# A change to a kernel

A Trainium2 kernel in raw Bass for eight cores. Each change is traced through the code before it is run; then its result is given, and at the end why.

## The inputs

From the reference program:

~~~python
kernel_name = 'mk_macaron_d1_jaxref_1024_1c3033'
def setup_inputs(seed: int = 0):
    np.random.seed(seed)
    _w = jnp.asarray
    def _L0_attn_setup():
        import jax, jax.numpy as jnp
        import numpy as np
        D_MODEL = 1024
        N_HEADS = 16
        D_HEAD = D_MODEL // N_HEADS
        SEQ = 4096
        BATCH = 1
        key = jax.random.key(seed)
        kx, kq, kk, kv, ko = jax.random.split(key, 5)
        scale = (1.0 / D_MODEL) ** 0.5
        return {'x': jax.random.normal(kx, (BATCH, SEQ, D_MODEL), dtype=jnp.float32), 'W_Q': jax.random.normal(kq, (D_MODEL, D_MODEL), dtype=jnp.float32) * scale, 'W_K': jax.random.normal(kk, (D_MODEL, D_MODEL), dtype=jnp.float32) * scale, 'W_V': jax.random.normal(kv, (D_MODEL, D_MODEL), dtype=jnp.float32) * scale, 'W_o': jax.random.normal(ko, (D_MODEL, D_MODEL), dtype=jnp.float32) * scale}
    _L0_attn_in = _L0_attn_setup()
    def _L0_ffn_setup():
        import jax, jax.numpy as jnp
        import numpy as np
        B, S, D, E = (4, 4096, 1024, 8)
        key = jax.random.key(seed)
        k1, k2, k3, k4, k5 = jax.random.split(key, 5)
        scale = 1.0 / np.sqrt(D)
        return {'x': jax.random.normal(k1, (B, S, D), dtype=jnp.float32), 'Wg': jax.random.normal(k2, (D, D), dtype=jnp.float32) * scale, 'bg': jnp.zeros((D,), dtype=jnp.float32), 'We': jax.random.normal(k3, (E, D, D), dtype=jnp.float32) * scale, 'be': jnp.zeros((E, D), dtype=jnp.float32)}
    _L0_ffn_in = _L0_ffn_setup()
    _d = {
        "L0_attn_x": _L0_attn_in["x"],
        "L0_attn_W_Q": _L0_attn_in["W_Q"],
        "L0_attn_W_K": _L0_attn_in["W_K"],
        "L0_attn_W_V": _L0_attn_in["W_V"],
        "L0_attn_W_o": _L0_attn_in["W_o"],
        "L0_ffn_Wg": _L0_ffn_in["Wg"],
        "L0_ffn_bg": _L0_ffn_in["bg"],
        "L0_ffn_We": _L0_ffn_in["We"],
        "L0_ffn_be": _L0_ffn_in["be"],
    }
    _x0 = _d["L0_attn_x"]
    _d["L0_attn_x"] = jax.random.normal(jax.random.fold_in(jax.random.key(seed), 1), (4, 4096, 1024), dtype=_x0.dtype)
    del _x0
    return _d
~~~

## The kernel

This version passes the check below. Parts that the changes do not touch are left out, as marked.

~~~python
import contextlib
import numpy as np
import concourse.bass as bass
import concourse.mybir as mybir
from concourse.bass_utils import run_bass_kernel_spmd
from concourse.bass_core_rust import IndirectOffsetOnAxis
F32 = mybir.dt.float32
BF16 = mybir.dt.bfloat16
U32 = mybir.dt.uint32
AX = mybir.AxisListType.X
AF = mybir.ActivationFunctionType
ALU = mybir.AluOpType
B, S, D, H, DH, E = 4, 4096, 1024, 16, 64, 8
NT = S // 128
NOWN = NT // 2
EXP_SHIFT = 20.0
LN_EPS = 1e-5
NEG_BIG = -1e30
SKIP = 65536
def build_masks(role):
    k = np.arange(128)[:, None]
    q = np.arange(128)[None, :]
    tri = np.where(k > q, NEG_BIG, 0.0)
    blk = np.full((128, 128), NEG_BIG if role == 0 else 0.0)
    return np.ascontiguousarray(np.concatenate([tri, blk], axis=1).astype(np.float32))
class Program:
    def __init__(self, nc):
        self.nc = nc
        self.parts = []
        self.sems = []
        self.end = nc.alloc_semaphore("phase_end")
        self.clear = nc.alloc_semaphore("phase_clear")
    def sem(self, name):
        s = self.nc.alloc_semaphore(name)
        self.sems.append(s)
        return s
    def phase(self, sp, pe, act, dve, pool):
        self.parts.append((sp, pe, act, dve, pool, self.sems))
        for s in self.sems:
            self.nc.release_semaphore(s)
        self.sems = []
    def run(self, e, which):
        for i, part in enumerate(self.parts):
            part[which](e)
            e.drain().then_inc(self.end, 1)
            e.wait_ge(self.end, 5 * (i + 1))
            if which == 4:
                for s in part[5]:
                    e.sem_clear(s)
                e.drain().then_inc(self.clear, 1)
            e.wait_ge(self.clear, i + 1)
def build_program():
    nc = bass.Bass("TRN2", target_bir_lowering=False)
    def din(name, shape):
        return nc.dram_tensor(name, shape, F32, kind="ExternalInput").ap()
    def scratch(name, shape, dt=F32):
        return nc.dram_tensor(name, shape, dt, kind="Internal").ap()
    x_in = din("x_in", [S, D])
    wg_in = din("wg_in", [D, D])
    bg_b = din("bg_b", [128, D])
    we_rows = din("we_rows", [E * 512, 2 * D])
    be_in = din("be_in", [E, D])
    wq_in = din("wq_in", [D, D])
    wk_in = din("wk_in", [D, D])
    wv_in = din("wv_in", [D, D])
    wo_in = din("wo_in", [D, D])
    mask_in = din("mask_in", [128, 256])
    out_d = nc.dram_tensor("out_d", [NOWN * 128, D], F32, kind="ExternalOutput").ap()
    we_d = scratch("we_d", [E * 512, 4 * D], BF16)
    x1_d = scratch("x1_d", [S, D])
    x2_d = scratch("x2_d", [NOWN * 128, D])
    kh_d = scratch("kh_d", [8, 128, S], BF16)
    kl_d = scratch("kl_d", [8, 128, S], BF16)
    qh_d = scratch("qh_d", [8, 128, NOWN * 128], BF16)
    ql_d = scratch("ql_d", [8, 128, NOWN * 128], BF16)
    v_d = scratch("v_d", [H, 128, NT * 128], BF16)
    def const(name, a):
        return nc.inline_tensor(np.ascontiguousarray(a, dtype=np.float32), name=name).ap()
    ident32 = const("ident32", np.eye(128))
    sconst_c = const("sconst_c", np.stack([np.full(128, LN_EPS), np.full(128, -EXP_SHIFT)], 1))
    ones_c = const("ones_c", np.ones((128, 128)))
    before_c = const("before_c", np.triu(np.ones((128, 128)), 1))
    iota_c_c = const("iota_c_c", np.broadcast_to(np.arange(128), (128, 128)))
    steps_c = const("steps_c", np.broadcast_to(128 * np.arange(48), (128, 48)))
    iota_s_c = const("iota_s_c", np.broadcast_to(np.arange(48), (128, 48)))
    iota_p_c = const("iota_p_c", np.arange(128).reshape(128, 1))
    first32_c = const("first32_c", np.broadcast_to((np.arange(128) % 32 == 0)[:, None], (128, 64)))
    tokno_c = const("tokno_c", np.arange(NT)[None, :] * 128 + np.arange(128)[:, None] + 1)
    A = nc.alloc_sbuf_tensor
    sconst = A("sconst", [128, 2], F32)
    id32 = A("id32", [128, 128], F32)
    maskf = A("maskf", [128, 256], F32)
    maskb = A("maskb", [128, 256], BF16)
    idb = A("idb", [128, 128], BF16)
    first32 = A("first32", [128, 64], F32)
    quarter = A("quarter", [128, 128], BF16)
    bg_sb = A("bg_sb", [128, D], F32)
    ones128 = A("ones128", [128, 128], F32)
    before128 = A("before128", [128, 128], F32)
    iota_c = A("iota_c", [128, 128], F32)
    steps = A("steps", [128, 48], F32)
    iota_s = A("iota_s", [128, 48], F32)
    iota_p = A("iota_p", [128, 1], F32)
    tokno = A("tokno", [128, NT], F32)
    PS = [nc.alloc_psum_tensor(f"ps{i}", [128, 1024], F32) for i in range(4)]
    eps_ap = sconst[:, 0:1]
    shift_ap = sconst[:, 1:2]
    prog = Program(nc)
    def sem(name):
        return prog.sem(name)
    def sems(name, n):
        return [prog.sem(f"{name}{i}") for i in range(n)]
    def pool_sems(name, n):
        return [nc.alloc_semaphore(f"{name}{i}") for i in range(n)]
    def phase_consts():
        s_cst = sem("cst")
        consts = [(id32, ident32), (sconst, sconst_c), (bg_sb, bg_b), (maskf, mask_in),
                  (ones128, ones_c), (before128, before_c), (iota_c, iota_c_c),
                  (steps, steps_c), (iota_s, iota_s_c), (iota_p, iota_p_c), (tokno, tokno_c), (first32, first32_c)]
        def sp(e):
            for sb, src in consts:
                e.dma_start(out=sb[:], in_=src).then_inc(s_cst, 16)
        def dve(e):
            e.wait_ge(s_cst, 16 * len(consts))
            e.tensor_copy(out=idb[:], in_=id32[:])
            e.tensor_copy(out=maskb[:], in_=maskf[:])
            e.memset(quarter[:, 0:32], 1.0)
            e.memset(quarter[:, 32:128], 0.0)
        def none(e):
            pass
        prog.phase(sp, none, none, dve, none)
    def phase_ffn(tag, src_d, dst_d, ntiles, split):
        ntok = ntiles * 128
        nb = ntiles + E - 1
        fs = contextlib.ExitStack()
        def T(name, shape, dt=F32):
            return fs.enter_context(nc.sbuf_tensor(tag + name, shape, dt))
        wg = T("wg", [128, 8 * D])
        we = T("we", [128, 16 * D], BF16)
        beb = T("beb", [128, D])
        xt = [T(f"xt{i}", [128, D]) for i in range(3)]
        xln = [T(f"xln{i}", [128, D]) for i in range(2)]
        xT = [T(f"xT{i}", [128, D]) for i in range(2)]
        lg = [T(f"lg{i}", [128, D]) for i in range(2)]
        exps = T("exps", [128, D], BF16)
        bns = [T(f"bns{i}", [128, 12]) for i in range(2)]
        mv = T("mv", [128, ntiles * 2])
        lnvar = T("lnvar", [128, ntiles])
        sume = T("sume", [128, ntiles])
        rec = T("rec", [128, ntiles])
        mx8 = [T(f"mx8{i}", [128, 8]) for i in range(2)]
        nmx = [T(f"nmx{i}", [128, 1]) for i in range(2)]
        mi8 = [T(f"mi8{i}", [128, 8], U32) for i in range(2)]
        eu = [T(f"eu{i}", [128, 1], U32) for i in range(2)]
        ef = [T(f"ef{i}", [128, 1]) for i in range(2)]
        oh = T("oh", [128, ntiles * 8])
        cnt = T("cnt", [128, (ntiles + 1) * 8])
        val = T("val", [128, ntiles * 4])
        cmp_e = T("cmpe", [128, 8 * ntiles])
        tl = T("tl", [128, 8])
        end = T("end", [128, 8])
        base = T("base", [128, 8])
        place = T("place", [128, ntiles * 8])
        slot = T("slot", [128, ntiles])
        ge = T("ge", [128, ntiles * (nb + 1)])
        toh = T("toh", [128, ntiles * nb])
        sdiv = T("sdiv", [128, ntiles])
        pmod = T("pmod", [128, ntiles])
        cmp_b = T("cmpb", [128, nb * 8])
        eb = T("eb", [128, nb])
        same = T("same", [128, nb])
        bsel = T("bsel", [128, nb])
        wsel = T("wsel", [128, nb])
        bidx = T("bidx", [128, nb], U32)
        widx = [T(f"widx{g}", [128, nb], U32) for g in range(4)]
        poh = [T(f"poh{i}", [128, 128]) for i in range(2)]
        tval = [T(f"tval{i}", [128, nb * 4]) for i in range(2)]
        gidx = T("gidx", [128, nb], U32)
        gfl = T("gfl", [128, nb])
        empty = T("empty", [128, nb])
        sfl = T("sfl", [128, nb])
        sidx = T("sidx", [128, nb], U32)
        stat = T("stat", [128, nb * 4])
        xg = [T(f"xg{i}", [128, D]) for i in range(4)]
# ... lines 185 to 189 left out
        def v3(t, b):
            return t[:].rearrange("p (a b) -> p a b", b=b)
# ... lines 192 to 195 left out
        def g(name):
            return sem(tag + "_" + name)
        s_wg = sems(tag + "_wg", 4)
        s_x = sems(tag + "_x", 3)
# ... lines 200 to 206 left out
        w_hi, w_lo = g("whi"), g("wlo")
        w_out = pool_sems(tag + "_wout", 2) if split else None
        e_xl = g("exl")
        e_xn, e_tp, e_xT, e_mm, e_ad, e_rl, e_fi = [g("e" + n) for n in ("xn", "tp", "xT", "mm", "ad",
                                                                          "rl", "fi")]
        def sp(e):
            def x_load(t):
                if t >= 3:
                    e.wait_ge(s_xn, t - 2)
                e.dma_start(out=xt[t % 3][:], in_=src_d[t * 128:(t + 1) * 128, :]).then_inc(s_x[t % 3], 16)
            def w_load(j):
                if j >= 2:
                    e.wait_ge(w_lo, j - 1)
                e.dma_start(out=wst[j % 2], in_=we_rows[j * 128:(j + 1) * 128, :]).then_inc(w_in[j % 2], 16)
            x_load(0)
            for q in range(4):
                e.dma_start(out=wg[:, q * 2048:(q + 1) * 2048].rearrange("p (c d) -> p c d", c=2),
                            in_=wg_in[q * 256:(q + 1) * 256, :].rearrange(
                                "(c p) d -> p c d", p=128)).then_inc(s_wg[q], 16)
            for t in range(1, ntiles):
                x_load(t)
                if split:
                    w_load(t - 1)
            if split:
                w_load(ntiles - 1)
        def pe(e):
            def gate_transposes(t):
                e.wait_ge(s_xn, t + 1)
                if t >= 2:
                    e.wait_ge(s_xT, t - 1)
                for c in range(8):
                    ins = e.transpose(out=PS[t % 2][:, c * 128:(c + 1) * 128],
                                      in_=xln[t % 2][:, c * 128:(c + 1) * 128], identity=id32[:])
                ins.then_inc(s_tp, 1)
# ... lines 241 to 253 left out
            def route():
                e.wait_ge(s_c, ntiles + 1)
                e.wait_ge(s_xT, ntiles)
                e.matmul(PS[0][:, 512:520], ones128[:], cnt3[:, ntiles, :], start=True, stop=True)
                e.matmul(PS[0][:, 0:ntiles * 8], before128[:], oh[:], start=True, stop=False)
                e.matmul(PS[0][:, 0:ntiles * 8], ones128[:], cnt[:, 0:ntiles * 8], start=False,
                         stop=True).then_inc(s_rt, 1)
                for t in range(ntiles):
                    e.wait_ge(s_po, t + 1)
                    e.wait_ge(s_tv, t + 1)
                    e.matmul(PS[1][:, 0:nb * 4], poh[t % 2][:], tval[t % 2][:], start=(t == 0),
                             stop=(t == ntiles - 1)).then_inc(s_om, 1)
            def tile_transposes(s):
                e.wait_ge(e_xn, s + 1)
                if s == 0:
                    e.wait_ge(s_ro, 1)
                if s == 1:
                    e.wait_ge(s_gi, 1)
                if s >= 2:
                    e.wait_ge(e_xl, s - 1)
                for c in range(8):
                    ins = e.transpose(out=PS[s % 2][:, c * 128:(c + 1) * 128],
                                      in_=xe[s % 2][:, c * 128:(c + 1) * 128], identity=id32[:])
                ins.then_inc(e_tp, 1)
# ... lines 278 to 307 left out
        def act(e):
            def deviation(t):
                e.wait_ge(s_ag, t + 1)
                e.activation(out=lnvar[:, t:t + 1], in_=mv[:, 2 * t + 1:2 * t + 2], func=AF.Ln,
                             bias=eps_ap).then_inc(s_lv, 1)
                e.wait_ge(s_lv, t + 1)
                e.activation(out=val3[:, t, 3:4], in_=lnvar[:, t:t + 1], func=AF.Exp,
                             scale=-0.5).then_inc(s_rs, 1)
            def gate_copy(t):
                e.wait_ge(s_tp, t + 1)
                if t >= 2:
                    e.wait_ge(s_gm, t - 1)
                e.activation(out=xT[t % 2][:], in_=PS[t % 2][:], func=AF.Copy).then_inc(s_xT, 1)
            def gate_exp(t):
                e.wait_ge(s_ng, t + 1)
                if t >= 1:
                    e.wait_ge(s_se, t)
                e.activation(out=exps[:], in_=lg[t % 2][:], func=AF.Exp, bias=nmx[t % 2][:],
                             accum_out=sume[:, t:t + 1]).then_inc(s_se, 1)
            def tile_copy(s):
                e.wait_ge(e_tp, s + 1)
                if s >= 2:
                    e.wait_ge(e_mm, 4 * (s - 1))
                e.activation(out=eh[s % 2][:], in_=PS[s % 2][:], func=AF.Copy).then_inc(e_xT, 1)
            def tile_relu(s):
                e.wait_ge(e_ad, s + 1)
                if s >= 2:
                    e.wait_ge(e_sc[s % 2], 16 * (s // 2))
                e.activation(out=ho[s % 2][:], in_=PS[2 + s % 2][:], func=AF.Relu,
                             scale=stat3[:, s, 1:2]).then_inc(e_rl, 1)
            def weight_high(j):
                e.wait_ge(w_in[j % 2], 16 * (j // 2 + 1))
                if j >= 2:
                    e.wait_ge(w_out[j % 2], 16 * (j // 2))
                e.activation(out=wpt[j % 2][:, 0:2048], in_=wst[j % 2], func=AF.Copy).then_inc(w_hi, 1)
            deviation(0)
            deviation(1)
            gate_copy(0)
            for t in range(ntiles):
                if t + 2 < ntiles:
                    deviation(t + 2)
                if t + 1 < ntiles:
                    gate_copy(t + 1)
                if split:
                    weight_high(t)
                gate_exp(t)
            tile_copy(0)
            for s in range(nb):
                if s + 1 < nb:
                    tile_copy(s + 1)
                tile_relu(s)
        def dve(e):
# ... lines 360 to 374 left out
            def gate_choice(t):
# ... lines 376 to 397 left out
                e.wait_ge(s_ef, t + 1)
                e.tensor_single_scalar(out=oh3[:, t, :], in_=iota_s[:, 0:8], scalar=ef[b][:],
                                       op=ALU.is_equal).then_inc(s_oh, 1)
                e.wait_ge(s_oh, t + 1)
                e.wait_ge(s_c, t + 1)
                e.tensor_add(out=cnt3[:, t + 1, :], in0=cnt3[:, t, :], in1=oh3[:, t, :]).then_inc(s_c, 1)
            def route():
                e.wait_ge(s_se, ntiles)
                e.tensor_copy(out=val3[:, :, 0], in_=tokno[:, 0:ntiles])
                e.tensor_copy(out=val3[:, :, 2], in_=mv3[:, :, 0])
                e.reciprocal(out=rec[:], in_=sume[:]).then_inc(s_ro, 1)
                e.wait_ge(s_rt, 1)
                e.tensor_tensor(out=v3(cmp_e, ntiles),
                                in0=PS[0][:, 512:520].unsqueeze(2).broadcast_to([128, 8, ntiles]),
                                in1=steps[:, 0:ntiles].unsqueeze(1).broadcast_to([128, 8, ntiles]),
                                op=ALU.is_gt).then_inc(s_ro, 1)
                e.wait_ge(s_ro, 2)
                e.tensor_scalar_mul(out=val3[:, :, 1], in0=rec[:], scalar1=0.5)
                e.tensor_reduce(out=tl[:], in_=v3(cmp_e, ntiles), axis=AX, op=ALU.add).then_inc(s_ro, 1)
                e.wait_ge(s_ro, 3)
                e.tensor_tensor_scan(out=end[:], data0=tl[:], data1=tl[:], initial=0.0, op0=ALU.add,
                                     op1=ALU.bypass).then_inc(s_ro, 1)
                e.wait_ge(s_ro, 4)
                e.tensor_tensor(out=v3(cmp_b, 8), in0=end[:].unsqueeze(1).broadcast_to([128, nb, 8]),
                                in1=iota_s[:, 0:nb].unsqueeze(2).broadcast_to([128, nb, 8]), op=ALU.is_le)
                e.tensor_sub(out=base[:], in0=end[:], in1=tl[:]).then_inc(s_ro, 1)
                e.wait_ge(s_ro, 5)
# ... lines 425 to 435 left out
                e.tensor_copy(out=bidx[:], in_=bsel[:])
                e.tensor_scalar(out=wsel[:], in0=bsel[:], scalar1=512.0, scalar2=iota_p[:, 0:1],
                                op0=ALU.mult, op1=ALU.add).then_inc(s_ro, 1)
                e.wait_ge(s_ro, 10)
# ... lines 440 to 442 left out
                e.scalar_tensor_tensor(out=v3(place, 8),
                                       in0=base[:].unsqueeze(1).broadcast_to([128, ntiles, 8]),
                                       scalar=128.0,
                                       in1=PS[0][:, 0:ntiles * 8].rearrange("p (a b) -> p a b", b=8),
# ... lines 447 to 452 left out
                e.tensor_tensor(out=ge3[:, :, 0:nb + 1],
                                in0=slot[:].unsqueeze(2).broadcast_to([128, ntiles, nb + 1]),
                                in1=steps[:, 0:nb + 1].unsqueeze(1).broadcast_to([128, ntiles, nb + 1]),
                                op=ALU.is_ge).then_inc(s_ro, 1)
                e.wait_ge(s_ro, 14)
# ... lines 458 to 463 left out
                for t in range(ntiles):
# ... lines 465 to 468 left out
                    e.tensor_tensor(out=v3(tval[t % 2], 4),
                                    in0=toh3[:, t, :].unsqueeze(2).broadcast_to([128, nb, 4]),
                                    in1=val3[:, t, :].unsqueeze(1).broadcast_to([128, nb, 4]),
                                    op=ALU.mult).then_inc(s_tv, 1)
                e.wait_ge(s_om, ntiles)
# ... lines 474 to 487 left out
            def tile_norm(s):
                e.wait_ge(e_x[s % 4], 16 * (s // 4 + 1))
                if s >= 2:
                    e.wait_ge(e_tp, s - 1)
                e.tensor_scalar(out=xe[s % 2][:], in0=xg[s % 4][:], scalar1=stat3[:, s, 2:3],
                                scalar2=stat3[:, s, 3:4], op0=ALU.subtract,
                                op1=ALU.mult).then_inc(e_xn, 1)
            def weight_low(j):
                e.wait_ge(w_hi, j + 1)
                e.tensor_sub(out=wpt[j % 2][:, 2048:4096], in0=wst[j % 2],
                             in1=wpt[j % 2][:, 0:2048]).then_inc(w_lo, 1)
            def tile_low(s):
                e.wait_ge(e_xT, s + 1)
                if s >= 2:
                    e.wait_ge(e_mm, 4 * (s - 1))
                e.tensor_sub(out=el[s % 2][:], in0=PS[s % 2][:], in1=eh[s % 2][:]).then_inc(e_xl, 1)
            def tile_sum(s):
                e.wait_ge(e_mm, 4 * (s + 1))
                e.wait_ge(e_b, 16 * (s + 1))
                e.tensor_add(out=PS[2 + s % 2][:], in0=PS[2 + s % 2][:], in1=beb[:]).then_inc(e_ad, 1)
                e.wait_ge(e_rl, s + 1)
                e.tensor_add(out=ho[s % 2][:], in0=ho[s % 2][:], in1=xg[s % 4][:]).then_inc(e_fi, 1)
# ... lines 510 to 528 left out
        def pool(e):
            def weights(s, q):
                if s >= 1:
                    e.wait_ge(e_mm, 4 * (s - 1) + q + 1)
                    e.wait_ge(e_w[q], 16 * s)
                e.indirect_dma_start(
                    out=we[:, q * 4096:(q + 1) * 4096], out_offset=None, in_=we_d,
                    in_offset=IndirectOffsetOnAxis(ap=widx[q][:, s:s + 1], axis=0),
                    bounds_check=last_row, oob_is_err=False).then_inc(e_w[q], 16)
            def bias(s):
                if s >= 1:
                    e.wait_ge(e_ad, s)
                e.indirect_dma_start(
                    out=beb[:], out_offset=None, in_=be_in,
                    in_offset=IndirectOffsetOnAxis(ap=bidx[:, s:s + 1], axis=0),
                    bounds_check=last_bias, oob_is_err=False).then_inc(e_b, 16)
            def rows(s):
                if s >= 4:
                    e.wait_ge(e_fi, s - 3)
                e.indirect_dma_start(
                    out=xg[s % 4][:], out_offset=None, in_=src_d,
                    in_offset=IndirectOffsetOnAxis(ap=gidx[:, s:s + 1], axis=0)).then_inc(e_x[s % 4], 16)
            def results(s):
                e.wait_ge(e_fi, s + 1)
                e.indirect_dma_start(
                    out=dst_d, out_offset=IndirectOffsetOnAxis(ap=sidx[:, s:s + 1], axis=0),
                    in_=ho[s % 2][:], in_offset=None, bounds_check=last_token,
                    oob_is_err=False).then_inc(e_sc[s % 2], 16)
            last_row, last_bias, last_token = [e.to_reg(n - 1) for n in (E * 512, E, ntok)]
# ... lines 558 to 587 left out
    def phase_kvq():
        fs = contextlib.ExitStack()
        def T(name, shape, dt=F32):
            return fs.enter_context(nc.sbuf_tensor("b" + name, shape, dt))
# ... lines 592 to 610 left out
        vb4 = vb[:].rearrange("p (h i c) -> p h i c", h=H, i=4)
        b_st, b_wh, b_wl = sems("b_st", 3), sem("b_wh"), sem("b_wl")
        b_x = sems("b_x", 3)
        b_bn, b_ag, b_lv, b_rs, b_xn = [sem("b_" + n) for n in ("bn", "ag", "lv", "rs", "xn")]
        b_tp, b_xh, b_xl = sem("b_tp"), sem("b_xh"), sem("b_xl")
        b_vm, b_vh, b_vl = sem("b_vm"), sem("b_vh"), sem("b_vl")
        b_om, b_oh, b_ol = sem("b_om"), sem("b_oh"), sem("b_ol")
        b_vs, b_ks, b_qs = pool_sems("b_store", 3)
        def sp(e):
            def x_load(t):
                if t >= 3:
                    e.wait_ge(b_xn, t - 2)
                e.dma_start(out=xt[t % 3][:], in_=x1_d[t * 128:(t + 1) * 128, :]).then_inc(b_x[t % 3], 16)
            for t in range(3):
                x_load(t)
            for j, (w, q) in enumerate(chunks):
                if j == 3:
                    x_load(3)
                if j >= 3:
                    e.wait_ge(b_wl, j - 2)
                e.dma_start(out=stage[:, (j % 3) * 2048:(j % 3) * 2048 + 2048].rearrange(
                                "p (c d) -> p c d", c=2),
                            in_=wsrc[w][q * 256:(q + 1) * 256, :].rearrange(
                                "(c p) d -> p c d", p=128)).then_inc(b_st[j % 3], 16)
            for t in range(4, NT):
                x_load(t)
        def pe(e):
            def transposes(t):
                e.wait_ge(b_xn, t + 1)
                if t >= 1:
                    e.wait_ge(b_xl, t)
                for c in range(8):
                    ins = e.transpose(out=PS[0][:, c * 128:(c + 1) * 128],
                                      in_=xln[t % 2][:, c * 128:(c + 1) * 128], identity=id32[:])
                ins.then_inc(b_tp, 1)
# ... lines 646 to 692 left out
        def act(e):
            def weight(j):
                w, q = chunks[j]
                e.wait_ge(b_st[j % 3], 16 * (j // 3 + 1))
                e.activation(out=wh[w][:, q * 2048:(q + 1) * 2048],
                             in_=stage[:, (j % 3) * 2048:(j % 3) * 2048 + 2048],
                             func=AF.Copy).then_inc(b_wh, 1)
            def deviation(t):
                e.wait_ge(b_ag, t + 1)
                e.activation(out=lnvar[:, t:t + 1], in_=mv[:, 2 * t + 1:2 * t + 2], func=AF.Ln,
                             bias=eps_ap).then_inc(b_lv, 1)
                e.wait_ge(b_lv, t + 1)
                e.activation(out=rs[:, t:t + 1], in_=lnvar[:, t:t + 1], func=AF.Exp,
                             scale=-0.5).then_inc(b_rs, 1)
            def x_high(t):
                g, i = t // 4, t % 4
                e.wait_ge(b_tp, t + 1)
                if g >= 2:
                    e.wait_ge(b_om, 16 * (g - 1))
                e.activation(out=xh[g % 2][:, i * 1024:(i + 1) * 1024], in_=PS[0][:],
                             func=AF.Copy).then_inc(b_xh, 1)
            def v_high(t):
                g, i = t // 4, t % 4
                e.wait_ge(b_vm, t + 1)
                if i == 0 and g >= 1:
                    e.wait_ge(b_vs, 16 * g)
                e.activation(out=vb4[:, :, i, 0:64],
                             in_=PS[1 + t % 2][:].rearrange("p (h c) -> p h c", c=64),
                             func=AF.Copy).then_inc(b_vh, 1)
            def out_high(g, c8, own):
                n = g * 16 + c8 + 8 * own
                e.wait_ge(b_om, n + 1)
                if c8 == 0 and g >= 1:
                    e.wait_ge(b_qs if own else b_ks, 32 * g)
                width = 256 if own else 512
                buf = qbh if own else kbh
                e.activation(out=buf[:, c8 * width:(c8 + 1) * width],
                             in_=PS[3][:, (n % 2) * 512:(n % 2) * 512 + width],
                             func=AF.Copy).then_inc(b_oh, 1)
            deviation(0)
            deviation(1)
# ... lines 734 to 758 left out
            def weight(j):
                w, q = chunks[j]
                e.wait_ge(b_wh, j + 1)
                cols = slice(q * 2048, (q + 1) * 2048)
                e.tensor_sub(out=wl[w][:, cols], in0=stage[:, (j % 3) * 2048:(j % 3) * 2048 + 2048],
                             in1=wh[w][:, cols]).then_inc(b_wl, 1)
# ... lines 765 to 778 left out
            def x_low(t):
                g, i = t // 4, t % 4
                e.wait_ge(b_xh, t + 1)
                if g >= 2:
                    e.wait_ge(b_om, 16 * (g - 1))
                cols = slice(i * 1024, (i + 1) * 1024)
                e.tensor_sub(out=xl[g % 2][:, cols], in0=PS[0][:], in1=xh[g % 2][:, cols]).then_inc(b_xl, 1)
            def v_low(t):
                i = t % 4
                e.wait_ge(b_vh, t + 1)
                e.tensor_sub(out=vb4[:, :, i, 64:128],
                             in0=PS[1 + t % 2][:].rearrange("p (h c) -> p h c", c=64),
                             in1=vb4[:, :, i, 0:64]).then_inc(b_vl, 1)
            def out_low(g, c8, own):
                n = g * 16 + c8 + 8 * own
                e.wait_ge(b_oh, n + 1)
                if c8 == 0 and g >= 1:
                    e.wait_ge(b_qs if own else b_ks, 32 * g)
                width = 256 if own else 512
                hi, lo = (qbh, qbl) if own else (kbh, kbl)
                cols = slice(c8 * width, (c8 + 1) * width)
                e.tensor_sub(out=lo[:, cols], in0=PS[3][:, (n % 2) * 512:(n % 2) * 512 + width],
                             in1=hi[:, cols]).then_inc(b_ol, 1)
            norm(0)
            norm(1)
            for t in range(4):
                x_low(t)
                weight(t)
                if t + 2 < 4:
                    norm(t + 2)
            for g in range(ng):
                for i in range(4):
                    if g == 0:
                        weight(4 + 2 * i)
                        weight(5 + 2 * i)
                    if i == 3 and g + 1 < ng:
                        norm(4 * (g + 1))
                    v_low(4 * g + i)
                for c8 in range(8):
                    if c8 % 2 == 1 and g + 1 < ng:
                        t = 4 * (g + 1) + c8 // 2
                        if c8 < 7:
                            norm(t + 1)
                        out_low(g, c8, 0)
                        x_low(t)
                    else:
                        out_low(g, c8, 0)
                for c8 in range(8):
                    out_low(g, c8, 1)
        def pool(e):
            for g in range(ng):
                e.wait_ge(b_vl, 4 * (g + 1))
                e.dma_start(out=v_d[:, :, g * 512:(g + 1) * 512].rearrange("h p c -> p h c"),
                            in_=vb[:].rearrange("p (h c) -> p h c", h=H)).then_inc(b_vs, 16)
                e.wait_ge(b_ol, 16 * g + 8)
                for src, dst in ((kbh, kh_d), (kbl, kl_d)):
                    e.dma_start(out=dst[:, :, g * 512:(g + 1) * 512].rearrange("c p t -> p c t"),
                                in_=src.rearrange("p (c t) -> p c t", c=8)).then_inc(b_ks, 16)
                e.wait_ge(b_ol, 16 * g + 16)
                for src, dst in ((qbh, qh_d), (qbl, ql_d)):
                    e.dma_start(out=dst[:, :, g * 256:(g + 1) * 256].rearrange("c p t -> p c t"),
                                in_=src.rearrange("p (c t) -> p c t", c=8)).then_inc(b_qs, 16)
            e.wait_ge(b_vs, 16 * ng)
            e.wait_ge(b_ks, 32 * ng)
            e.wait_ge(b_qs, 32 * ng)
        prog.phase(sp, pe, act, dve, pool)
    def phase_attention(attT, wo_sb):
        fs = contextlib.ExitStack()
        def T(name, shape, dt=F32):
            return fs.enter_context(nc.sbuf_tensor("a" + name, shape, dt))
        NQ = NOWN * 128
        k2 = [T(f"k2{i}", [128, S], BF16) for i in range(2)]
        qh = [T(f"qh{i}", [128, NQ], BF16) for i in range(2)]
        ql = [T(f"ql{i}", [128, NQ], BF16) for i in range(2)]
        v2 = [T(f"v2{i}", [128, NT * 128], BF16) for i in range(2)]
        p32 = [T(f"p32{i}", [128, 1024]) for i in range(3)]
        ph = [T(f"ph{i}", [128, 1024], BF16) for i in range(6)]
        pl = [T(f"pl{i}", [128, 1024], BF16) for i in range(6)]
        ssum = T("ssum", [128, 512])
        lnr = T("lnr", [64, 512])
        rec = T("rec", [64, 512])
        olow = T("olow", [64, 512])
        osum = T("osum", [64, 512])
        fs.close()
        a_k, a_q, a_v = sems("a_k", 2), sems("a_q", 2), sems("a_v", 2)
        a_wo = sem("a_wo")
        a_s, a_p, a_h0, a_h1, a_pl = [sem("a_" + n) for n in ("s", "p", "h0", "h1", "pl")]
        a_o, a_ps, a_ss = sem("a_o"), sem("a_ps"), sem("a_ss")
        a_r, a_lr, a_rc, a_ol, a_os, a_at = [sem("a_" + n) for n in ("r", "lr", "rc", "ol", "os", "at")]
        pairs = [(h, w, m) for h in range(H) for w in range(4) for m in range(4 * w + 4)]
        number = {u: n for n, u in enumerate(pairs)}
        ended = {n: h * 4 + w for n, (h, w, m) in enumerate(pairs) if m == 4 * w + 3}
        last = {(h, w): number[(h, w, 4 * w + 3)] for h in range(H) for w in range(4)}
        def first_col(w, m):
            return max(0, m - 4 * w) * 128
        def cols(t, w, m):
            return t[:].rearrange("p (b q) -> p b q", b=2)[:, :, first_col(w, m):512]
        def out_ps(g):
            return PS[2][:, (g % 2) * 512:(g % 2) * 512 + 512]
        def sum_ps(g):
            return PS[3][:, (g % 2) * 512:(g % 2) * 512 + 512]
        def sp(e):
            def head(h):
                b, c, r = h % 2, h // 2, (h % 2) * 64
                if h >= 2:
                    e.wait_ge(a_o, last[(h - 2, 3)] + 1)
                for i, src in enumerate((kh_d, kl_d)):
                    e.dma_start(out=k2[b][i * 64:(i + 1) * 64, :], in_=src[c, r:r + 64, :]).then_inc(a_k[b], 16)
                for buf, src in ((qh, qh_d), (ql, ql_d)):
                    for i in range(2):
                        e.dma_start(out=buf[b][i * 64:(i + 1) * 64, :],
                                    in_=src[c, r:r + 64, :]).then_inc(a_q[b], 16)
                e.dma_start(out=v2[b][:], in_=v_d[h]).then_inc(a_v[b], 16)
            head(0)
            head(1)
            e.dma_start(out=wo_sb[:].rearrange("p (c d) -> p c d", c=8),
                        in_=wo_in.rearrange("(c p) d -> p c d", p=128)).then_inc(a_wo, 16)
            for h in range(2, H):
                head(h)
            e.wait_ge(a_wo, 16)
        def pe(e):
            def scores(n):
                h, w, m = pairs[n]
                b, c0 = h % 2, first_col(w, m)
                if (w, m) == (0, 0):
                    e.wait_ge(a_k[b], 32 * (h // 2 + 1))
                    e.wait_ge(a_q[b], 64 * (h // 2 + 1))
                if n >= 2:
                    e.wait_ge(a_p, n - 1)
                for j in range(2):
                    o = PS[n % 2][:, j * 512 + c0:j * 512 + 512]
                    keys = k2[b][:, (2 * m + j) * 128:(2 * m + j + 1) * 128]
                    e.matmul(o, keys, qh[b][:, w * 512 + c0:w * 512 + 512], start=True, stop=False)
                    if m >= 4 * w:
                        e.matmul(PS[n % 2][:, j * 512 + c0:j * 512 + c0 + 128], idb[:],
                                 maskb[:, j * 128:(j + 1) * 128], start=False, stop=False,
                                 skip_group_check=True)
                    ins = e.matmul(o, keys, ql[b][:, w * 512 + c0:w * 512 + 512], start=False, stop=True)
                ins.then_inc(a_s, 1)
            def values(n):
                h, w, m = pairs[n]
                g, c0 = h * 4 + w, first_col(w, m)
                e.wait_ge(a_pl, n + 1)
                if m == 0:
                    if w == 0:
                        e.wait_ge(a_v[h % 2], 16 * (h // 2 + 1))
                    if g >= 2:
                        e.wait_ge(a_os, g - 1)
                for j in range(2):
                    v = v2[h % 2][:, (2 * m + j) * 128:(2 * m + j + 1) * 128]
                    o = out_ps(g)[:, c0:512]
                    e.matmul(o, v, ph[n % 6][:, j * 512 + c0:j * 512 + 512], start=(m == 0 and j == 0),
                             stop=False, skip_group_check=True)
                    ins = e.matmul(o, v, pl[n % 6][:, j * 512 + c0:j * 512 + 512], start=False,
                                   stop=(m == 4 * w + 3 and j == 1), skip_group_check=True)
                ins.then_inc(a_o, 1)
            def part_sums(n):
                h, w, m = pairs[n]
                g, c0 = h * 4 + w, first_col(w, m)
                if m == 0 and g >= 2:
                    e.wait_ge(a_lr, g - 1)
                for i, (buf, j) in enumerate(((ph, 0), (ph, 1), (pl, 0), (pl, 1))):
                    moving = buf[n % 6][:, j * 512 + c0:j * 512 + 512]
                    if m == 0 and i == 0:
                        ins = e.matmul(sum_ps(g)[:, c0:512], quarter[:], moving, start=True, stop=False,
                                       skip_group_check=True)
                    else:
                        ins = e.matmul(sum_ps(g)[i * 32:i * 32 + 32, c0:512], quarter[:, 0:32], moving,
                                       start=False, stop=(m == 4 * w + 3), tile_position=(0, i * 32),
                                       skip_group_check=True)
                return ins
            def row_sums(g):
                e.wait_ge(a_ss, g + 1)
                e.matmul(sum_ps(g)[0:64, :], first32[:, 0:64], ssum[:], start=True, stop=True).then_inc(a_r, 1)
            scores(0)
            scores(1)
            for n in range(len(pairs) + 6):
                if n + 2 < len(pairs):
                    scores(n + 2)
                if 0 <= n - 2 < len(pairs):
                    values(n - 2)
                    if n % 2 == 1:
                        part_sums(n - 3)
                        part_sums(n - 2).then_inc(a_ps, 1)
                if n - 5 in ended:
                    row_sums(ended[n - 5])
        def act(e):
            def exps(n):
                h, w, m = pairs[n]
                e.wait_ge(a_s, n + 1)
                if n >= 3:
                    e.wait_ge(a_pl, n - 2)
                    e.wait_ge(a_h0, n - 2)
                    e.wait_ge(a_h1, n - 2)
                e.activation(out=cols(p32[n % 3], w, m), in_=cols(PS[n % 2], w, m), func=AF.Exp,
                             scale=0.125, bias=shift_ap).then_inc(a_p, 1)
            def high(n):
                h, w, m = pairs[n]
                c0 = first_col(w, m)
                e.wait_ge(a_p, n + 1)
                if n >= 6:
                    e.wait_ge(a_ps, (n - 6) // 2 + 1)
                e.activation(out=ph[n % 6][:, c0:512], in_=p32[n % 3][:, c0:512],
                             func=AF.Copy).then_inc(a_h0, 1)
            def sums(g):
                e.wait_ge(a_ps, (last[(g // 4, g % 4)] + 1) // 2)
                if g >= 1:
                    e.wait_ge(a_r, g)
                e.activation(out=ssum[:], in_=sum_ps(g), func=AF.Copy).then_inc(a_ss, 1)
            def finish(g):
                e.wait_ge(a_r, g + 1)
                if g >= 1:
                    e.wait_ge(a_rc, g)
                e.activation(out=lnr[:], in_=sum_ps(g)[0:64, :], func=AF.Ln).then_inc(a_lr, 1)
                e.wait_ge(a_o, last[(g // 4, g % 4)] + 1)
                if g >= 1:
                    e.wait_ge(a_os, g)
                e.activation(out=olow[:], in_=out_ps(g)[64:128, :], func=AF.Copy).then_inc(a_ol, 1)
                e.wait_ge(a_lr, g + 1)
                if g >= 1:
                    e.wait_ge(a_at, g)
                e.activation(out=rec[:], in_=lnr[:], func=AF.Exp, scale=-1.0).then_inc(a_rc, 1)
            exps(0)
            for n in range(len(pairs) + 7):
                if n + 1 < len(pairs):
                    exps(n + 1)
                if n < len(pairs):
                    high(n)
                if n - 3 in ended:
                    sums(ended[n - 3])
                if n - 6 in ended:
                    finish(ended[n - 6])
        def dve(e):
            def parts(n):
                h, w, m = pairs[n]
                e.wait_ge(a_p, n + 1)
                if n >= 6:
                    e.wait_ge(a_ps, (n - 6) // 2 + 1)
                c0 = first_col(w, m)
                e.tensor_copy(out=ph[n % 6][:, 512 + c0:1024],
                              in_=p32[n % 3][:, 512 + c0:1024]).then_inc(a_h1, 1)
                e.wait_ge(a_h0, n + 1)
                e.wait_ge(a_h1, n + 1)
                e.tensor_sub(out=cols(pl[n % 6], w, m), in0=cols(p32[n % 3], w, m),
                             in1=cols(ph[n % 6], w, m)).then_inc(a_pl, 1)
            def finish(g):
                h, w = g // 4, g % 4
                r = (h % 2) * 64
                e.wait_ge(a_ol, g + 1)
                if g >= 1:
                    e.wait_ge(a_at, g)
                e.tensor_add(out=osum[:], in0=out_ps(g)[0:64, :], in1=olow[:]).then_inc(a_os, 1)
                e.wait_ge(a_os, g + 1)
                e.wait_ge(a_rc, g + 1)
                q0 = (h // 2) * NQ + w * 512
                e.tensor_mul(out=attT[r:r + 64, q0:q0 + 512], in0=osum[:], in1=rec[:]).then_inc(a_at, 1)
            for n in range(len(pairs) + 8):
                if n < len(pairs):
                    parts(n)
                if n - 7 in ended:
                    finish(ended[n - 7])
        def none(e):
            pass
        prog.phase(sp, pe, act, dve, none)
    def phase_out(attT, wo_sb):
        fs = contextlib.ExitStack()
        def T(name, shape, dt=F32):
            return fs.enter_context(nc.sbuf_tensor("o" + name, shape, dt))
        x1b = [T(f"x1{i}", [128, D]) for i in range(2)]
        x2b = [T(f"x2{i}", [128, D]) for i in range(2)]
        fs.close()
        o_mm, o_ad = sem("o_mm"), sem("o_ad")
        o_x, o_s = sems("o_x", 2), pool_sems("o_s", 2)
        def sp(e):
            for j in range(NOWN):
                b = j % 2
                if j >= 2:
                    e.wait_ge(o_ad, j - 1)
                e.dma_start(out=x1b[b][:], in_=x1_d[2 * j * 128:(2 * j + 1) * 128, :]).then_inc(o_x[b], 16)
        def pe(e):
            for j in range(NOWN):
                b = j % 2
                if j >= 2:
                    e.wait_ge(o_ad, j - 1)
                for n in range(2):
                    for c in range(8):
                        ins = e.matmul(PS[b][:, n * 512:(n + 1) * 512],
                                       attT[:, c * 2048 + j * 128:c * 2048 + (j + 1) * 128],
                                       wo_sb[:, c * 1024 + n * 512: c * 1024 + n * 512 + 512],
                                       start=(c == 0), stop=(c == 7))
                ins.then_inc(o_mm, 1)
        def dve(e):
            for j in range(NOWN):
                b = j % 2
                e.wait_ge(o_x[b], 16 * (j // 2 + 1))
                e.wait_ge(o_mm, j + 1)
                if j >= 2:
                    e.wait_ge(o_s[b], 16 * (j // 2))
                e.tensor_add(out=x2b[b][:], in0=x1b[b][:], in1=PS[b][:]).then_inc(o_ad, 1)
        def pool(e):
            for j in range(NOWN):
                b = j % 2
                e.wait_ge(o_ad, j + 1)
                e.dma_start(out=x2_d[j * 128:(j + 1) * 128, :], in_=x2b[b][:]).then_inc(o_s[b], 16)
            for b in range(2):
                e.wait_ge(o_s[b], 16 * (NOWN // 2))
        def none(e):
            pass
        prog.phase(sp, pe, none, dve, pool)
    phase_consts()
    phase_ffn("fa", x_in, x1_d, NT, True)
    phase_kvq()
    with contextlib.ExitStack() as kept:
        attT = kept.enter_context(nc.sbuf_tensor("attT", [128, 8 * NOWN * 128], F32))
        wo_sb = kept.enter_context(nc.sbuf_tensor("wo_sb", [128, 8 * D], F32))
        phase_attention(attT, wo_sb)
        phase_out(attT, wo_sb)
    phase_ffn("fb", x2_d, out_d, NOWN, False)
    with nc.Block() as block:
        @block.sync
        def _(e):
            prog.run(e, 0)
        @block.tensor
        def _(e):
            prog.run(e, 1)
        @block.scalar
        def _(e):
            prog.run(e, 2)
        @block.vector
        def _(e):
            prog.run(e, 3)
        @block.gpsimd
        def _(e):
            prog.run(e, 4)
    return nc
def stage_inputs(inputs):
# ... lines 1115 to 1122 left out
    bev = np.asarray(inputs["L0_ffn_be"], np.float32)
    bg_bc = np.ascontiguousarray(np.broadcast_to(bgv[None, :], (128, D)))
    we_rows = np.ascontiguousarray(
        we.reshape(E, 4, 2, 128, D).transpose(0, 1, 3, 2, 4).reshape(E * 512, 2 * D))
# ... lines 1127 to 1142 left out
def gather_output(results):
    out = np.empty((B, S, D), np.float32)
    for c in range(8):
        b, r = c // 2, c % 2
        sh = np.asarray(results[c]["out_d"]).reshape(NOWN, 128, D)
        for j in range(NOWN):
            g = 2 * j + r
            out[b, g * 128:(g + 1) * 128, :] = sh[j]
    return out
def kernel(**inputs):
    nc = build_program()
    in_maps = stage_inputs(inputs)
    res = run_bass_kernel_spmd(nc, in_maps, core_ids=list(range(8)))
    return gather_output(res.results)
~~~

## The check

Each version is built for the chip and then run in the instruction-level simulator with its race detector on. The run must end, and the outputs must be finite and agree with the reference within bounds. A version can fail by a data race, a semaphore race, a deadlock, NaN or inf, wrong values, a read of memory that it has not written, or a refusal by the build. The simulator fills memory that was never written with NaN and refuses most reads of bytes that still belong to an earlier tile.

## Change 1, to the kernel above

~~~diff
--- before.py
+++ after.py
@@ -84,7 +84,6 @@
     steps_c = const("steps_c", np.broadcast_to(128 * np.arange(48), (128, 48)))
     iota_s_c = const("iota_s_c", np.broadcast_to(np.arange(48), (128, 48)))
     iota_p_c = const("iota_p_c", np.arange(128).reshape(128, 1))
-    first32_c = const("first32_c", np.broadcast_to((np.arange(128) % 32 == 0)[:, None], (128, 64)))
     tokno_c = const("tokno_c", np.arange(NT)[None, :] * 128 + np.arange(128)[:, None] + 1)
     A = nc.alloc_sbuf_tensor
     sconst = A("sconst", [128, 2], F32)
@@ -92,7 +91,6 @@
     maskf = A("maskf", [128, 256], F32)
     maskb = A("maskb", [128, 256], BF16)
     idb = A("idb", [128, 128], BF16)
-    first32 = A("first32", [128, 64], F32)
     quarter = A("quarter", [128, 128], BF16)
     bg_sb = A("bg_sb", [128, D], F32)
     ones128 = A("ones128", [128, 128], F32)
@@ -116,7 +114,7 @@
         s_cst = sem("cst")
         consts = [(id32, ident32), (sconst, sconst_c), (bg_sb, bg_b), (maskf, mask_in),
                   (ones128, ones_c), (before128, before_c), (iota_c, iota_c_c),
-                  (steps, steps_c), (iota_s, iota_s_c), (iota_p, iota_p_c), (tokno, tokno_c), (first32, first32_c)]
+                  (steps, steps_c), (iota_s, iota_s_c), (iota_p, iota_p_c), (tokno, tokno_c)]
         def sp(e):
             for sb, src in consts:
                 e.dma_start(out=sb[:], in_=src).then_inc(s_cst, 16)
@@ -855,7 +853,9 @@
         ph = [T(f"ph{i}", [128, 1024], BF16) for i in range(6)]
         pl = [T(f"pl{i}", [128, 1024], BF16) for i in range(6)]
         ssum = T("ssum", [128, 512])
-        lnr = T("lnr", [64, 512])
+        half = T("half", [64, 512])
+        total = T("total", [32, 512])
+        lnr = T("lnr", [32, 512])
         rec = T("rec", [64, 512])
         olow = T("olow", [64, 512])
         osum = T("osum", [64, 512])
@@ -863,7 +863,7 @@
         a_k, a_q, a_v = sems("a_k", 2), sems("a_q", 2), sems("a_v", 2)
         a_wo = sem("a_wo")
         a_s, a_p, a_h0, a_h1, a_pl = [sem("a_" + n) for n in ("s", "p", "h0", "h1", "pl")]
-        a_o, a_ps, a_ss = sem("a_o"), sem("a_ps"), sem("a_ss")
+        a_o, a_ps, a_ss, a_hf = sem("a_o"), sem("a_ps"), sem("a_ss"), sem("a_hf")
         a_r, a_lr, a_rc, a_ol, a_os, a_at = [sem("a_" + n) for n in ("r", "lr", "rc", "ol", "os", "at")]
         pairs = [(h, w, m) for h in range(H) for w in range(4) for m in range(4 * w + 4)]
         number = {u: n for n, u in enumerate(pairs)}
@@ -936,7 +936,7 @@
                 h, w, m = pairs[n]
                 g, c0 = h * 4 + w, first_col(w, m)
                 if m == 0 and g >= 2:
-                    e.wait_ge(a_lr, g - 1)
+                    e.wait_ge(a_ss, g - 1)
                 for i, (buf, j) in enumerate(((ph, 0), (ph, 1), (pl, 0), (pl, 1))):
                     moving = buf[n % 6][:, j * 512 + c0:j * 512 + 512]
                     if m == 0 and i == 0:
@@ -947,12 +947,9 @@
                                        start=False, stop=(m == 4 * w + 3), tile_position=(0, i * 32),
                                        skip_group_check=True)
                 return ins
-            def row_sums(g):
-                e.wait_ge(a_ss, g + 1)
-                e.matmul(sum_ps(g)[0:64, :], first32[:, 0:64], ssum[:], start=True, stop=True).then_inc(a_r, 1)
             scores(0)
             scores(1)
-            for n in range(len(pairs) + 6):
+            for n in range(len(pairs) + 2):
                 if n + 2 < len(pairs):
                     scores(n + 2)
                 if 0 <= n - 2 < len(pairs):
@@ -960,8 +957,6 @@
                     if n % 2 == 1:
                         part_sums(n - 3)
                         part_sums(n - 2).then_inc(a_ps, 1)
-                if n - 5 in ended:
-                    row_sums(ended[n - 5])
         def act(e):
             def exps(n):
                 h, w, m = pairs[n]
@@ -989,7 +984,7 @@
                 e.wait_ge(a_r, g + 1)
                 if g >= 1:
                     e.wait_ge(a_rc, g)
-                e.activation(out=lnr[:], in_=sum_ps(g)[0:64, :], func=AF.Ln).then_inc(a_lr, 1)
+                e.activation(out=lnr[:], in_=total[:], func=AF.Ln).then_inc(a_lr, 1)
                 e.wait_ge(a_o, last[(g // 4, g % 4)] + 1)
                 if g >= 1:
                     e.wait_ge(a_os, g)
@@ -997,7 +992,8 @@
                 e.wait_ge(a_lr, g + 1)
                 if g >= 1:
                     e.wait_ge(a_at, g)
-                e.activation(out=rec[:], in_=lnr[:], func=AF.Exp, scale=-1.0).then_inc(a_rc, 1)
+                e.activation(out=rec[0:32, :], in_=lnr[:], func=AF.Exp, scale=-1.0)
+                e.activation(out=rec[32:64, :], in_=lnr[:], func=AF.Exp, scale=-1.0).then_inc(a_rc, 1)
             exps(0)
             for n in range(len(pairs) + 7):
                 if n + 1 < len(pairs):
@@ -1032,9 +1028,19 @@
                 e.wait_ge(a_rc, g + 1)
                 q0 = (h // 2) * NQ + w * 512
                 e.tensor_mul(out=attT[r:r + 64, q0:q0 + 512], in0=osum[:], in1=rec[:]).then_inc(a_at, 1)
+            def bands(g):
+                e.wait_ge(a_ss, g + 1)
+                e.tensor_add(out=half[:], in0=ssum[0:64, :], in1=ssum[64:128, :]).then_inc(a_hf, 1)
+                e.wait_ge(a_hf, g + 1)
+                if g >= 1:
+                    e.wait_ge(a_lr, g)
+                e.tensor_add(out=total[:], in0=half[0:32, :], in1=half[32:64, :]).then_inc(a_r, 1)
+                e.wait_ge(a_r, g + 1)
             for n in range(len(pairs) + 8):
                 if n < len(pairs):
                     parts(n)
+                if n - 4 in ended:
+                    bands(ended[n - 4])
                 if n - 7 in ended:
                     finish(ended[n - 7])
         def none(e):
~~~

### Trace

1. The hunks in order:
 - Constants: `first32_c`, `first32` and its load are dropped; `16 * len(consts)` follows the list.
 - Buffers: `half` [64,512] and `total` [32,512] are new; `lnr` shrinks to 32 rows.
 - Semaphores: `a_hf` is new.
 - `part_sums`: the wait moves from `a_lr` to `a_ss`, guarding `PS[3]`.
 - PE: `row_sums` is removed and the loop ends at `len(pairs) + 2`.
 - ACT `finish`: Ln reads `total`, and two Exps fill `rec[0:32]` and `rec[32:64]`.
 - DVE: `bands(g)` is new, called at `n - 4 in ended`, and now increments `a_r`.

2. Is the arithmetic kept? `quarter` has ones in columns 0:32 and zeros elsewhere. The first matmul (`start=True`, 128 output rows) puts the ph j=0 sum in rows 0:32 and zeros below. The others add ph j=1, pl j=0 and pl j=1 to bands 1, 2 and 3. Every row of a band is equal. `half` rows 0:32 hold b0+b2 and rows 32:64 hold b1+b3; `total` is b0+b1+b2+b3 in 32 equal rows. Two Exps of -ln give 64 rows of `rec`. The value matches the old `first32` product.

3. Is `PS[3]` reused too early? Bank g%2 was last used by g-2. Its only reader is now `sums(g-2)`, whose completion makes `a_ss` = g-1, which is exactly the new wait. At m=0, `first_col` is 0, so the `start=True` matmul covers all 512 columns and all four quadrants; the bits that `row_sums` used to clear are cleared here. PE writes one bank while ACT reads the other.

4. Removed waits: `row_sums` held PE on `a_ss`; the reader of `ssum` is now DVE, which waits `a_ss >= g + 1`. `sums(g)` overwrites `ssum` after `a_r >= g`. That increment comes from the `total` add of g-1, issued only after `a_hf >= g`, so the `half` add had finished reading `ssum`.

5. New buffers, first trip g=0: `half` is written after `a_ss` 1; `a_hf` 1 is waited for; `total` is written; `a_r` 1 is waited for by DVE and by ACT's Ln. At g=1, `half` is rewritten after DVE's own closing `a_r >= 1`, and `total` after `a_lr >= 1`, when Ln has read it. Each byte read has been written: `half` all 64 rows, `total` and `lnr` all 32, `rec` both halves.

6. The first Exp carries no increment. Does `a_rc` cover it? ACT is strict FIFO, and both Exps follow the `a_lr` and `a_at` waits; the second's completion carries `a_rc`. The Trainium skill's ScalarE page does not state completion order in so many words. The writes fall in disjoint rows of the same form and length, and the kernel signals runs of operations by their last one elsewhere, as in `route` before `s_ro`. Only a small doubt remains.

7. Does a cycle of waits arise? Let L be a window's last pair; L is odd, and the tightest spacing is L = L'+4.
 - PE raises `a_ps` for L at trip L+2, after `scores(L+4)`, which needs `a_p` L+3.
 - ACT runs `sums(g)` at trip L+3, after `exps(L+4)`, which needs `a_pl` L+2. Its `a_r >= g` comes from DVE trip L'+4 = L, before `parts(L+1)`.
 - DVE runs `bands(g)` at trip L+4. `parts(L+4)` needs `high(L+4)`, from ACT trip L+4, after `sums`. `a_lr >= g` comes from ACT trip L'+6 = L+2.
 - ACT `finish(g)` at L+6 needs `a_r` g+1, from DVE trip L+4. Of DVE, `exps(L+7)` in that trip needs only `parts(L+4)`, which precedes `bands`.
 - Last pair 639: PE's final trip is 641, odd, and sums 638 and 639, making `a_ps` 320. ACT does `sums(63)` at 642 and `finish` at 645; DVE does `bands` at 643 and `finish` at 646. All ranges reach these trips.
 All edges point backward in trip order or, within one trip, follow the order ACT, DVE, PE.

8. Space per partition, attention phase: `attT` 65536, `wo_sb` 32768, `k2` 16384, `qh` and `ql` 16384, `v2` 16384, `p32` 12288, `ph` and `pl` 24576, seven 2048-byte tiles 14336: 198656. Constants: 8+512+1024+512+256+256+4096+512+512+512+192+192+4+128 = 8716. The sum is 207372 against about 212992. It fits, with small padding to spare.

9. Operand legality, ACT: `rec[32:64, :]` from `lnr` at partition 0 is one input with a shifted output, starting on a quadrant; `olow` from `out_ps(g)[64:128, :]` already shifts in the same manner. Ln reads SBUF, written by `bands`.

10. Operand legality, DVE: `in0=ssum[0:64, :], in1=ssum[64:128, :]` are two SBUF tensor inputs starting at partitions 0 and 64, quadrants 0 and 2. `in0=half[0:32, :], in1=half[32:64, :]` start at 0 and 32. The Trainium skill's VectorE page treats these as the instructions that can hang with a later Vector instruction reading through the shared interface. Is either exposed? After the first add DVE waits `a_hf >= g + 1`, which only that add raises; after the second it waits `a_r >= g + 1`. Each has a wait on it before the next Vector instruction, so the hang condition is not met.

11. The wait does not settle whether the instruction is accepted. The same page states that the compiler back end compares the start partitions of the SBUF inputs of `tensor_tensor` and refuses the instruction with NCC_IBIR297 when they differ. `tensor_add` is such an operation; both inputs are static and in SBUF, and they differ: 0 against 64, then 0 against 32. No printed line of the earlier kernel depends on this form: `finish` pairs PSUM with `olow`, then `osum` with `rec`, both at partition 0, and the other two-SBUF-input adds and subtractions start at 0. `Bass("TRN2", target_bir_lowering=False)` leaves some doubt about which checks the build applies.

12. Weighing: values, buffer reuse, waits, ends of loops and space all hold. The remaining fault is met at build time: two vector additions whose SBUF inputs start at different partitions. The closing waits remove the hang but not the stated refusal. The forecast is a refusal by the build; the alternative is a pass, if the build does not apply that check.

Verdict before the run: the build refuses it (chance of passing: 45 in 100).

### Result

The version passed the check. It also gave the right result on a Trainium2 chip.

## Why change 1 passed

A near version failed with a data race:

~~~text
RaceCondition: Serialization hazard (Vector (DVE) instruction with SBUF inputs in different quadrants then Vector (DVE) read through the second SBUF read interface): the earlier instruction is DVE instruction #1025 and engine DVE is only synchronized with DVE instructions through #1024 when the current instruction issues; the earlier instruction's two SBUF tensor inputs start in different quadrants (groups of 32 partitions), the current one has two SBUF tensor inputs or may run in a two-port perf mode (trn2: and reads a quadrant of the earlier one's second input), and the engine does not wait until it is empty before any instruction after the earlier one, the current one included: it can han [cut]
~~~

From that version to this one:

~~~diff
--- before.py
+++ after.py
@@ -1036,4 +1036,5 @@
                     e.wait_ge(a_lr, g)
                 e.tensor_add(out=total[:], in0=half[0:32, :], in1=half[32:64, :]).then_inc(a_r, 1)
+                e.wait_ge(a_r, g + 1)
             for n in range(len(pairs) + 8):
                 if n < len(pairs):
~~~

The riskiest lines are the two additions in `bands`. `in0=ssum[0:64, :], in1=ssum[64:128, :]` starts in quadrants 0 and 2, and `in0=half[0:32, :], in1=half[32:64, :]` in quadrants 0 and 1. The VectorE page calls such an instruction one that can hang together with a later Vector instruction that reads a quadrant of its second input through the second SBUF read interface, unless a wait on it, an explicit drain or a held instruction comes between.

After the first addition stands `e.wait_ge(a_hf, g + 1)`, which only that addition can satisfy. After the second stands the closing `e.wait_ge(a_r, g + 1)`, the one line that the near version lacks. Without it, DVE goes on to `parts` of the next trip, where `tensor_copy` can follow with the second addition still running. The message says exactly this: the engine is synchronized only through #1024 while #1025 is the instruction with split inputs. The message does not name the line, but number 1025 must be an addition into `total`: the addition into `half` has its own wait in both versions, and the one line that differs follows the addition into `total`. The deciding rule is in both the page and the message.

The same page says the compiler back end refuses differing start partitions with NCC_IBIR297. This build accepted them, and the kernel ran correctly on the chip, so that refusal does not govern this build path.

The rest holds too: `a_ss` guards `PS[3]` and `a_r` guards `ssum`.

The trace in hindsight. Step 11 went wrong. It took "the compiler back end compares the start partitions" as a check that this build applies, and the verdict rested on it. The code prints `Bass("TRN2", target_bir_lowering=False)`; the step noted this doubt and left it open. Printed code alone does not settle which refusals that path makes. It does show that the additions were written for the hang rule: the closing `e.wait_ge(a_r, g + 1)` guards no data hazard at once after it, so it makes sense only as the wait of step 10, which read it correctly.

Step 5 is right that `half` is rewritten after that closing wait, but the order would hold without it: the next addition into `half` waits for `a_ss`, and `sums` raises that count only after its own wait for `a_r`. The line's real work is the one in step 10. Step 7's "tightest spacing is L = L'+4" is right for w = 0, and its last-trip numbers recount correctly: 640 pairs, `a_ps` 320. Step 8's sums, 198656 and 8716, also recount.

To carry over. When a change adds a Vector operation whose two SBUF inputs start in different quadrants, check that a wait on it, an explicit drain or a held instruction comes between it and the next Vector instruction that reads a quadrant of its second input through the second SBUF read interface, after the last such operation as well. A back-end refusal stated on a page is not by itself a refusal by this build.
